# A change to a kernel

A Trainium2 kernel in raw Bass. Each change is traced through the code before it is run; then its result is given, and at the end why.

## The inputs

From the reference program:

~~~python
kernel_name = 'mk_macaron_d2_jaxref_r8_988ce7'
~~~

The reference program's inputs, by name, type and shape:

~~~text
L0_attn_x: float32 [4, 512, 128]
L0_attn_Wq: float32 [128, 128]
L0_attn_bq: float32 [128]
L0_attn_Wk: float32 [128, 128]
L0_attn_bk: float32 [128]
L0_attn_Wv: float32 [128, 128]
L0_attn_bv: float32 [128]
L0_attn_Wo: float32 [128, 128]
L0_attn_bo: float32 [128]
L0_attn_phase: float32 [16, 3]
L0_attn_threshold: float32 []
L0_attn_temperature: float32 []
L0_ffn_wqkv: float32 [2, 128, 1536]
L0_ffn_q_scale: float32 [2, 64]
L0_ffn_k_scale: float32 [2, 64]
L0_ffn_wo: float32 [2, 512, 128]
L0_ffn_ln_g: float32 [2, 128]
L0_ffn_ln_b: float32 [2, 128]
L0_ffn_w1: float32 [2, 128, 682]
L0_ffn_b1: float32 [2, 682]
L0_ffn_w2: float32 [2, 341, 128]
L0_ffn_b2: float32 [2, 128]
L1_attn_qkv_w: float32 [128, 384]
L1_attn_qkv_b: float32 [384]
L1_attn_qn_scale: float32 [8]
L1_attn_qn_bias: float32 [8]
L1_attn_kn_scale: float32 [8]
L1_attn_kn_bias: float32 [8]
L1_attn_ttt_gate: float32 [128, 512]
L1_attn_ttt_val: float32 [128, 512]
L1_attn_ttt_proj: float32 [512, 128]
L1_attn_proj_w: float32 [128, 128]
L1_attn_proj_b: float32 [128]
L1_ffn_ln_gamma: float32 [128]
L1_ffn_ln_beta: float32 [128]
L1_ffn_router_w: float32 [128, 8]
L1_ffn_gate_up_w: float32 [8, 128, 1024]
L1_ffn_down_w: float32 [8, 512, 128]
L1_ffn_shared_gate_up_w: float32 [128, 256]
L1_ffn_shared_down_w: float32 [128, 128]
~~~

## The kernel

This version passes the check below. Parts that the changes do not touch are left out, as marked.

~~~python
import numpy as np
import concourse.bass as bass
from concourse import mybir
from contextlib import ExitStack
F32 = mybir.dt.float32
BF16 = mybir.dt.bfloat16
F32R = mybir.dt.float32r
U32 = mybir.dt.uint32
I32 = mybir.dt.int32
ALU = mybir.AluOpType
ACT = mybir.ActivationFunctionType
AX = mybir.AxisListType
B, L, D = 4, 512, 128
P = 128
TPB = L // P
LN_EPS = 1e-5
DEPTH, HEADS, DH, WINDOW = 2, 8, 64, 64
INNER = HEADS * DH
QK_SCALE = 8.0
HID = 341
HCH = [(0, 128), (128, 128), (256, HID - 256)]
NCH = INNER // P
UNITS = 2 * TPB
NH, HD = 16, 8
SPLIT_Q = (0, 0, 1, 1, 0, 2)
SPLIT_K = (0, 1, 0, 1, 2, 0)
KS = HD * len(SPLIT_Q)
A_SCALE = float(1.0 / np.sqrt(HD))
MASK_CLAMP = 40.0
MF = 6
E, F, FS = 8, 512, 128
FCH = F // P
TH = 4 * D
LR, NS_ITERS, TTT_STEPS = 0.1, 5, 2
NS_A, NS_B, NS_C = 3.4445, -4.775, 2.0315
GRAD_SCALE = 2.0 / (B * L * D)
LS = 36
LN2 = float(np.log(2.0))
C_ID, C_ONES, C_BLK64, C_BLK8, C_MASK, C_IOTA, C_SEL = 0, 128, 256, 384, 512, 768, 800
C_N = C_SEL + E * 128
def shape_constants():
    c = np.zeros((P, C_N), np.float32)
    r = np.arange(P)
    c[:, C_ID:C_ID + P] = np.eye(P)
# ... lines 45 to 51 stand in the diff
    c[:, C_MASK + P:C_MASK + 2 * P] = np.where(ok, 0.0, -1e30)
    c[:, C_IOTA:C_IOTA + TPB * E] = np.tile(np.arange(E), TPB)
    for e in range(E):
        c[[e, 32 + e, 64 + e], C_SEL + e * P:C_SEL + (e + 1) * P] = 1.0
    return c
def rotary_tables():
    half = np.arange(0, DH, 2, dtype=np.float32)
    inv = (np.float32(1.0) / np.float32(10000.0) ** (half / np.float32(DH))).astype(np.float32)
    t = np.arange(L, dtype=np.float32)
    fr = (t[:, None] * inv[None]).astype(np.float32).astype(np.float64)
    base = (half + np.float32(0.4 * DH)) / np.float32(1.4 * DH)
    power = (t - L // 2) / np.float32(WINDOW // 2)
    sc = base[None].astype(np.float64) ** power[:, None].astype(np.float64)
    two = lambda a: np.concatenate([a, a], 1).T
    cos, sin, sc = two(np.cos(fr)), two(np.sin(fr)), two(sc)
    sign = np.where(np.arange(DH) < DH // 2, -1.0, 1.0)[:, None]
    tabs = [cos * sc * QK_SCALE, sign * sin * sc * QK_SCALE, cos / sc, sign * sin / sc]
    return np.stack([np.tile(a, (2, 1)) for a in tabs], 1).astype(np.float32)
def position_tables():
    pos = (np.arange(L, dtype=np.float32) / np.float32(L) * np.float32(2 * np.pi)).astype(np.float64)
    t = np.stack([np.sin(pos), np.cos(pos), np.sin(pos / 2), np.cos(pos / 2)])
    return np.tile(t[None], (NH, 1, 1)).astype(np.float32)
START = 1
def at(n, per, k=0):
    return n * per + k
def reuse(n, per, k, depth):
    return at(n, per, k - depth + 1 if k >= depth else 0)
def build(nc, I, out, stop=None):
    ctx = ExitStack()
    with ctx:
        sems = {}
        def s(name):
            if name not in sems:
                sems[name] = ctx.enter_context(nc.semaphore(name))
            return sems[name]
        def sb(name, shape, dt=F32):
            return ctx.enter_context(nc.sbuf_tensor(name, shape, dt))
        PS = ctx.enter_context(nc.psum_tensor("PS", [P, 8, 512], F32))
# ... lines 90 to 104 left out
        fcol = sb("fcol", [P, DEPTH, 16])
# ... lines 106 to 119 left out
        lnc, lnq, lnr, lnt = (sb(n, [P, L]) for n in ("ln_centered", "ln_square", "ln_rstd", "ln_scaled"))
# ... lines 121 to 163 left out
        def plain_wait(eng):
            eng.sem_inc(s("passed"), 1)
# ... lines 166 to 174 left out
        def ln_square(e):
            act = nc.scalar
            act.wait_ge(s("ln_centred"), START + e + 1)
            act.activation(lnq[:], lnc[:], ACT.Square).then_inc(s("ln_squared"), 1)
# ... lines 179 to 184 left out
        def ln_act(e, var_bank):
            ln_square(e)
# ... lines 187 to 191 left out
        def ln_scale(e, gamma, beta, dst, free=()):
            v = nc.vector
            v.wait_ge(s("ln_rstd_step"), START + at(e, 2, 2))
            v.scalar_tensor_tensor(lnt[:], lnc[:], gamma, lnr[:], ALU.mult, ALU.mult).then_inc(s("ln_scaled_done"), 1)
            v.wait_ge(s("ln_scaled_done"), START + e + 1)
            for name, count in free:
                v.wait_ge(s(name), START + count)
            v.tensor_scalar(dst, lnt[:], beta, None, ALU.add).then_inc(s("ln_done"), 1)
        def ln_dve(src, e, mean_bank, gamma, beta, dst, free=()):
            ln_centre(src, e, mean_bank)
            ln_scale(e, gamma, beta, dst, free)
# ... lines 203 to 208 left out
        h_hi, h_lo = carve([WINDOW + L], F32R), carve([WINDOW + L], F32R)
        wqkv_hi = carve([DEPTH, 3 * INNER], F32R)
        wswap_hi = carve([DEPTH, 2 * HEADS, 2, DH // 2], F32R)
        memory[0] = arena
        y = carve([B, L])
        t_sq = carve([2, L])
        start = taken[0]
        t_cos, t_sin, t_rot, t_rn = (carve([2, L]) for _ in range(4))
        end, taken[0] = taken[0], start
        gl = carve([2, L])
        hid = carve([3, L])
        assert taken[0] <= end
        taken[0] = end
        qs = carve([NCH, L])
        ks = carve([NCH, WINDOW + L])
        vs = carve([2, TPB, INNER])
        pr = carve([2, 4, P])
        pn = carve([2, 4, P])
        pT = carve([2, 4, P])
        nmax, psum_, pinv = (carve([2, 4]) for _ in range(3))
        oT = carve([NCH, L])
        h2 = carve([L])
        ln2 = carve([L])
        PIECES = 2 * NCH
        FIRST = 3
        def ffn_walk(eng, f, enter, project, normalise, project_values, step, tail):
            first = B * DEPTH * f
            enter(first, 0, 0, None)
            for j in range(PIECES + 1):
                if j < PIECES:
# ... lines 239 to 245 stand in the diff
                for u in range(PIECES + FIRST + 1):
                    step(N, u, nx)
                tail(N, layer, b, nx)
            for layer in range(DEPTH):
                with eng.Fori(0, B - 1) as b:
                    one(layer, b, (b + 1 + B * (DEPTH * f + layer), layer, b + 1))
                one(layer, B - 1, (B * (DEPTH * f + layer + 1), layer + 1, 0) if layer + 1 < DEPTH else None)
        def e_input(f, b, prologue):
            return first_ln[f"ffn{f}"] + (0 if prologue else 2 * b - 1)
        def e_hidden(f, layer, b):
            if layer == 0:
                return first_ln[f"ffn{f}"] + (2 * b + 2 if type(b) is not int else 2 * B - 1)
            return b + (first_ln[f"ffn{f}"] + 2 * B)
        def ffn_weights():
            return [(w[:, layer], hi[:, layer], lo[:, layer]) for layer in range(DEPTH)
                    for w, hi, lo in ((wqkv, wqkv_hi, wqkv_lo), (wswap, wswap_hi, wswap_lo))]
        FFN_SPLITS = 2 * DEPTH
        def ffn_pe(pe, f):
            pe.wait_ge(s("low_by_dve"), START + FFN_SPLITS * (f + 1))
            def enter(N, layer, b, part):
                if layer == 0:
                    e = e_input(f, b, part is None)
                    if part in (0, None):
                        ln_mean(xT[:, b, :], 5)
                    if part in (1, None):
                        ln_variance(e, 6)
            def project(N, layer, j):
                J = at(N, PIECES, j)
                if j == 0:
                    pe.wait_ge(s("h_ready"), START + at(N, 4, 4))
                pe.wait_ge(s("rot_products"), START + J)
                pe.wait_ge(s("qk_squared"), START + J)
                c = j // 2 + (NCH if j % 2 else 0)
                h = (h_hi[:, WINDOW:], h_lo[:, WINDOW:])
                w = tuple(a[:, layer, c * P:(c + 1) * P] for a in (wqkv_hi, wqkv_lo))
                product(pe, PS[:, 5, :], w, *h).then_inc(s("proj"), 1)
                w = tuple(a[:, layer, 2 * c:2 * c + 2, :, :].rearrange("p a b c -> p (a b c)") for a in (wswap_hi, wswap_lo))
                product(pe, PS[:, 6, :], w, *h).then_inc(s("proj"), 1)
            def normalise(N, j, fresh):
                J = at(N, PIECES, j)
                pe.wait_ge(s("qk_squared"), START + J + 1)
# ... lines 287 to 305 stand in the diff
                pe.matmul(PS[:, par, :], ident_b[:], mask_b[:].rearrange("p a b -> p (a b)"), start=True, stop=False,
                          skip_group_check=True)
                r = slice(DH * par, DH * par + DH)
# ... lines 309 to 316 stand in the diff
                if u >= 2:
                    pe.wait_ge(s("pT_ready"), START + at(N, UNITS, u - 1))
                for t in range(TPB):
                    tr = pe.transpose(PS[:, 2 + u % 2, t * P:(t + 1) * P], pn[:, u % 2, t, :], ident)
                tr.then_inc(s("pT_done"), 1)
            def values(N, u):
                c, par = u // 2, u % 2
                pe.wait_ge(s("pT_ready"), START + at(N, UNITS, u + 1))
                if u == 0:
                    pe.wait_ge(s("y_added"), START + at(N, 1))
                elif par == 0:
                    pe.wait_ge(s("oT_ready"), START + at(N, NCH, c))
                for t in range(TPB):
                    for w in range(2):
                        mm = pe.matmul(PS[DH * par:DH * par + DH, 4, t * P + w * WINDOW:t * P + (w + 1) * WINDOW],
                                       vs[:, 1 - w, t, u * DH:(u + 1) * DH], pT[:, par, t, w * WINDOW:(w + 1) * WINDOW],
                                       start=True, stop=True)
                mm.then_inc(s("pv_done"), 1)
            def step(N, u, nx):
                if nx and u == 0:
                    enter(*nx, 0)
                if u < UNITS:
                    scores(N, u)
                if nx:
                    if u == 0:
                        enter(*nx, 1)
                    if FIRST <= u < PIECES + FIRST:
                        project(nx[0], nx[1], u - FIRST)
                    if FIRST < u <= PIECES + FIRST:
                        normalise(nx[0], u - FIRST - 1, False)
                if 1 <= u <= UNITS:
                    turned(N, u - 1)
                if 2 <= u <= UNITS + 1:
                    values(N, u - 2)
            def tail(N, layer, b, nx):
                e = e_hidden(f, layer, b)
                def fill(*pieces):
                    for i in pieces if nx else ():
                        project_values(nx[0], nx[1], i)
                pe.wait_ge(s("oT_ready"), START + at(N, NCH, NCH))
# ... lines 357 to 368 stand in the diff
                        pe.wait_ge(s("hid_ready"), START + at(N, 3, c - 1))
                    pe.matmul(PS[0:n, 2 + c % 2, :], w1[:, layer, o:o + n], ln2[:], start=True, stop=True).then_inc(s("ffn_proj"), 1)
                    pe.matmul(PS[0:n, 5 + c % 2, :], w1[:, layer, HID + o:HID + o + n], ln2[:], start=True,
                              stop=True).then_inc(s("ffn_proj"), 1)
                for c, (o, n) in enumerate(HCH):
                    pe.wait_ge(s("hid_ready"), START + at(N, 3, c + 1))
                    mm = pe.matmul(PS[:, 4, :], w2[0:n, layer, c, :], hid[0:n, c, :], start=c == 0, stop=c == 2)
                mm.then_inc(s("ffn_out"), 1)
            ffn_walk(pe, f, enter, project, normalise, project_values, step, tail)
        def ffn_act(act, f):
            def enter(N, layer, b, part):
                e = e_input(f, b, part is None)
                if layer == 0 and part in (0, None):
                    ln_square(e)
                if layer == 0 and part in (1, None):
                    ln_rstd(e, 6)
                if part in (0, 1):
                    return
                if layer == 0:
# ... lines 388 to 394 stand in the diff
                act.wait_ge(s("rot_cos"), START + at(N, PIECES, j + 1))
                act.wait_ge(s("qk_sums"), START + reuse(N, PIECES, j, 2))
                act.activation(t_sq[:, j % 2, :], PS[:, 5, :], ACT.Square).then_inc(s("qk_squared"), 1)
            def normalise(N, j, fresh):
                J = at(N, PIECES, j)
                act.wait_ge(s("qk_sums"), START + J + 1)
                act.wait_ge(s("qk_rnorm"), START + reuse(N, PIECES, j, 2))
                act.wait_ge(s("qk_scaled"), START + reuse(N, PIECES, j, 2))
                act.activation(t_rn[:, j % 2, :], PS[:, 7, :], ACT.Ln, bias=c_tiny, scale=2.0 ** LS).then_inc(s("qk_log"), 1)
                act.wait_ge(s("qk_log"), START + J + 1)
                act.activation(t_rn[:, j % 2, :], t_rn[:, j % 2, :], ACT.Exp, bias=c_norm, scale=-0.5).then_inc(s("qk_rnorm"), 1)
            def project_values(N, layer, i):
# ... lines 407 to 414 stand in the diff
                if u < UNITS:
                    act.wait_ge(s("nmax_ready"), START + at(N, UNITS, u + 1))
                    act.wait_ge(s("p_normed"), START + reuse(N, UNITS, u, 2))
                    for t in range(TPB):
                        act.activation(pr[:, u % 2, t, :], PS[:, u % 2, t * P:(t + 1) * P], ACT.Exp,
                                       bias=nmax[:, u % 2, t:t + 1],
                                       accum_out=psum_[:, u % 2, t:t + 1]).then_inc(s("p_exp"), 1)
                if nx:
                    if u < 2:
                        enter(*nx, u + 1)
                    if FIRST <= u < PIECES + FIRST:
                        project(nx[0], nx[1], u - FIRST)
                    if FIRST < u <= PIECES + FIRST:
                        normalise(nx[0], u - FIRST - 1, False)
                if u >= 3 and u % 2 and u <= UNITS + 1:
                    c = (u - 3) // 2
                    act.wait_ge(s("pv_done"), START + at(N, UNITS, 2 * c + 2))
                    if c == 0:
                        act.wait_ge(s("wo_ready"), START + at(N, 1))
                    act.activation(oT[:, c, :], PS[:, 4, :], ACT.Copy).then_inc(s("oT_ready"), 1)
            def tail(N, layer, b, nx):
                e = e_hidden(f, layer, b)
                def fill(i):
                    if nx:
                        project_values(nx[0], nx[1], i)
                fill(0)
# ... lines 441 to 451 stand in the diff
                    act.activation(gl[0:n, c % 2, :], PS[0:n, 5 + c % 2, :], ACT.Gelu,
                                   bias=fcol[0:n, layer, 10 + c:11 + c]).then_inc(s("gelu_ready"), 1)
                act.preload_act_table_set("natural_log_exp_and_others")
            act.preload_act_table_set("natural_log_exp_and_others")
            if f:
                act.wait_ge(s("ffn_loaded"), START + 80)
            for w, hi, _ in ffn_weights():
                act.activation(hi, w, ACT.Copy).then_inc(s("weights_high"), 1)
            ffn_walk(act, f, enter, project, normalise, project_values, step, tail)
        def ffn_dve(v, f):
            def enter(N, layer, b, part):
                e = e_input(f, b, part is None)
                if layer == 0 and part in (0, None):
                    ln_centre(xT[:, b, :], e, 5)
                if part in (0, 1):
                    return
                if layer == 0:
                    ln_scale(e, c_one, c_zero, y[:, b, :])
# ... lines 470 to 476 stand in the diff
                v.tensor_tensor(h_lo[0:64, WINDOW:], y[0:64, b, :], h_hi[0:64, WINDOW:].bitcast(F32),
                                ALU.subtract).then_inc(s("h_ready"), 1)
                v.tensor_tensor(h_lo[64:128, WINDOW + 1:WINDOW + L], y[64:128, b, 0:L - 1],
                                h_hi[64:128, WINDOW + 1:WINDOW + L].bitcast(F32), ALU.subtract).then_inc(s("h_ready"), 1)
            def project(N, layer, j):
                tab = 2 * (j % 2)
                v.wait_ge(s("qk_rotated"), START + reuse(N, PIECES, j, 2))
                v.wait_ge(s("proj"), START + at(N, 2 * PIECES, 2 * j + 1))
                v.tensor_tensor(t_cos[:, j % 2, :], PS[:, 5, :], rot[:, layer, tab, :], ALU.mult).then_inc(s("rot_cos"), 1)
                v.wait_ge(s("proj"), START + at(N, 2 * PIECES, 2 * j + 2))
                v.tensor_tensor(t_sin[:, j % 2, :], PS[:, 6, :], rot[:, layer, tab + 1, :],
                                ALU.mult).then_inc(s("rot_products"), 1)
            def normalise(N, j, fresh):
                J, c = at(N, PIECES, j), j // 2
                v.wait_ge(s("qk_rotated"), START + J + 1)
                v.wait_ge(s("qk_rnorm"), START + J + 1)
                if not fresh:
                    v.wait_ge(s("scores_ready"), START + at(N, UNITS, 2 * c + 2 - UNITS))
                dst = qs[:, c, :] if j % 2 == 0 else ks[:, c, WINDOW:]
                v.scalar_tensor_tensor(dst, t_rn[:, j % 2, :], 1e12, t_rot[:, j % 2, :], ALU.min,
                                       ALU.mult).then_inc(s("qk_scaled"), 1)
            def project_values(N, layer, i):
# ... lines 499 to 506 stand in the diff
                if u < UNITS:
                    v.wait_ge(s("scores_ready"), START + at(N, UNITS, u + 1))
                    v.wait_ge(s("p_exp"), START + at(N, TPB * UNITS, TPB * (u - 1) if u >= 2 else 0))
                    v.tensor_reduce(nmax[:, u % 2, :], PS[:, u % 2, :].rearrange("p (a b) -> p a b", a=TPB), AX.X,
                                    ALU.max, negate=True).then_inc(s("nmax_ready"), 1)
                if nx:
                    if FIRST <= u < PIECES + FIRST:
                        project(nx[0], nx[1], u - FIRST)
                if u < UNITS:
                    v.wait_ge(s("p_exp"), START + at(N, TPB * UNITS, TPB * u + TPB))
                    v.wait_ge(s("p_normed"), START + reuse(N, UNITS, u, 2))
                    v.reciprocal(pinv[:, u % 2, :], psum_[:, u % 2, :]).then_inc(s("pinv_ready"), 1)
                if 1 <= u <= UNITS:
                    w = u - 1
                    v.wait_ge(s("pT_done"), START + at(N, UNITS, w + 1))
                    v.wait_ge(s("pv_done"), START + reuse(N, UNITS, w, 2))
                    v.tensor_copy(pT[:, w % 2, :, :].rearrange("p a b -> p (a b)"), PS[:, 2 + w % 2, :]).then_inc(s("pT_ready"), 1)
                if nx and u == 1:
                    enter(*nx, 2)
                if nx and FIRST < u <= PIECES + FIRST:
                    normalise(nx[0], u - FIRST - 1, False)
            def tail(N, layer, b, nx):
                e = e_hidden(f, layer, b)
                def fill(i):
                    if nx:
                        project_values(nx[0], nx[1], i)
                v.wait_ge(s("wo_ready"), START + at(N, 1, 1))
                v.tensor_tensor(y[:, b, :], y[:, b, :], PS[:, 2, :], ALU.add).then_inc(s("wo_added"), 1)
                v.wait_ge(s("wo_added"), START + at(N, 1, 1))
                plain_wait(v)
                v.tensor_copy(h2[0:64], y[0:64, b, :]).then_inc(s("h2_ready"), 1)
# ... lines 538 to 547 stand in the diff
                                           gl[0:n, c % 2, :], ALU.add, ALU.mult).then_inc(s("hid_ready"), 1)
                v.wait_ge(s("ffn_out"), START + at(N, 1, 1))
                v.scalar_tensor_tensor(y[:, b, :], PS[:, 4, :], fcol[:, layer, 6:7], y[:, b, :], ALU.add,
                                       ALU.add).then_inc(s("y_added"), 1)
                if layer == DEPTH - 1:
                    v.wait_ge(s("y_added"), START + at(N, 1, 1))
                    v.scalar_tensor_tensor(xT[:, b, :], y[:, b, :], 0.5, xT[:, b, :], ALU.mult, ALU.add).then_inc(s("x_ready"), 1)
            if f:
                v.wait_ge(s("ffn_loaded"), START + 80)
            for k, (w, hi, lo) in enumerate(ffn_weights()):
                v.wait_ge(s("weights_high"), START + FFN_SPLITS * f + k + 1)
                v.tensor_tensor(lo, w, hi.bitcast(F32), ALU.subtract).then_inc(s("low_by_dve"), 1)
            ffn_walk(v, f, enter, project, normalise, project_values, step, tail)
        def ffn_pool(g, f):
            def project(N, layer, j):
                g.wait_ge(s("rot_cos"), START + at(N, PIECES, j + 1))
                g.wait_ge(s("rot_products"), START + at(N, PIECES, j + 1))
                g.wait_ge(s("qk_scaled"), START + reuse(N, PIECES, j, 2))
                g.tensor_tensor(t_rot[:, j % 2, :], t_cos[:, j % 2, :], t_sin[:, j % 2, :], ALU.add).then_inc(s("qk_rotated"), 1)
            def step(N, u, nx):
                if nx and FIRST <= u < PIECES + FIRST:
                    project(nx[0], nx[1], u - FIRST)
                if u < UNITS:
                    g.wait_ge(s("pinv_ready"), START + at(N, UNITS, u + 1))
# ... lines 572 to 591 stand in the diff
        m_k = carve([MF, L])
        m_t = carve([6, L])
        ang, turns, ang_f, sc = (carve([8]) for _ in range(4))
        turns_i = turns.bitcast(I32)
        phase = carve([8])
        def load_sync(sp):
            sp.dma_start(phase[0:NH, :], I["phase"]).then_inc(s("phase_loaded"), 16)
            sp.dma_start(pos[0:NH, :, :], I["pos"]).then_inc(s("phase_loaded"), 16)
            for name, dst in (("acol", acol), ("aw", aw), ("bv_row", bv_row)):
                sp.dma_start(dst[:], I[name]).then_inc(s("attn_loaded"), 16)
            for name, dst in (("xT", xT[:]), ("con", con[:]), ("fcol", fcol[:]), ("wqkv", wqkv), ("wswap", wswap)):
                sp.dma_start(dst, I[name]).then_inc(s("first_loads"), 16)
            for layer in range(DEPTH):
                sp.dma_start(rot[:, layer, :, :], I["rot"]).then_inc(s("first_loads"), 16)
            sp.dma_start(wo, I["wo"]).then_inc(s("ffn_loaded"), 16)
            sp.dma_start(w1, I["w1"]).then_inc(s("ffn_loaded"), 16)
            sp.dma_start(w2, I["w2"]).then_inc(s("ffn_loaded"), 16)
            sp.wait_ge(s("mask_rows"), START + 2)
            sp.dma_start(mq_dram.rearrange("h f n -> h (f n)"), m_q[0:NH].rearrange("p a b -> p (a b)")).then_inc(s("mask_stored"), 16)
            sp.dma_start(mk_dram.rearrange("h f n -> h (f n)"), m_k[0:NH].rearrange("p a b -> p (a b)")).then_inc(s("mask_stored"), 16)
            for name, dst in (("sgu", sgu), ("sdn", sdn), ("rw", rw), ("mcol", mcol)):
                sp.dma_start(dst[:], I[name]).then_inc(s("late_loads"), 16)
            for name, dst in (("tqkv", tqkv), ("tcol", tcol), ("th_g", th_g), ("th_v", th_v), ("th_pT", th_pT),
                              ("th_p", th_p), ("tpw", tpw)):
                sp.dma_start(dst[:], I[name]).then_inc(s("late_loads"), 16)
        def load_experts(sp, m):
            sp.wait_ge(s("x_ready"), START + x_of("ttt" if m else "moe0"))
            for e in range(E):
                sp.dma_start(gu[:, e, :], I["gu"][:, e, :]).then_inc(s(f"experts{e // 4}_loaded"), 16)
                sp.dma_start(dn[:, e, :, :], I["dn"][:, e, :, :]).then_inc(s(f"experts{e // 4}_loaded"), 16)
        def load_dve(v):
# ... lines 623 to 634 left out
            for layer in range(DEPTH):
                for i in range(4):
                    v.tensor_scalar(rot[:, layer, i, :], rot[:, layer, i, :], fcol[:, layer, i:i + 1], None,
# ... lines 638 to 831 left out
        def nothing(i, st):
# ... lines 833 to 870 left out
        def attn_act(act):
# ... lines 872 to 888 left out
            def values(i, st):
# ... lines 890 to 893 left out
                act.activation(o_sb[:, hp, b, :], PS[:, 6, 0:P], ACT.Copy).then_inc(s("o_copied"), 1)
            act.preload_act_table_set("natural_log_exp_and_others")
            stepping(act, scored, quarter, values, nothing)
        def attn_dve(v):
# ... lines 898 to 910 left out
            def turned(i, st):
                hp, b = st // B, st % B
                v.wait_ge(s("a_pv"), START + at(i, STEPS, st))
                if b == 0:
                    h = i * HEADS_PER_PASS + hp
                    plain_wait(v)
# ... lines 917 to 921 left out
            stepping(v, scored, quarter, nothing, turned)
# ... lines 923 to 993 left out
        def split_high(act, m):
            for k, e in enumerate(SPLIT_ORDER):
                if e < E and e % 4 == 0:
                    act.wait_ge(s(f"experts{e // 4}_loaded"), START + 128 * (m + 1))
                for w, hi, _ in split_weights(e):
                    act.activation(hi, w, ACT.Copy).then_inc(s("weights_high"), 1)
# ... lines 1000 to 1071 left out
        def moe_act(act, m):
            act.wait_ge(s("x_ready"), START + x_of(f"moe{m}"))
            def ahead(b, part):
                e = b + first_ln[f"moe{m}"]
                if part == 0:
                    ln_square(e)
# ... lines 1078 to 1083 left out
            def take_input(b):
                act.wait_ge(s("moe_proj"), START + at(b + B * m, 2 * NMC))
                act.wait_ge(s("ln_done"), START + b + first_ln[f"moe{m}"] + 1)
                plain_wait(act)
                act.activation(m_hi, m_next, ACT.Copy).then_inc(s("moe_input"), 1)
            def one(b, last):
                n = b + B * m
                for k in range(NMC + LAG + 1):
# ... lines 1092 to 1097 left out
                    if 1 <= k <= NMC:
# ... lines 1099 to 1101 left out
                        act.activation(mh_hi[:, j % HIDDEN, :], mh[:, j % 3, :], ACT.Copy).then_inc(s("hidden_high"), 1)
                    if k == NMC + 1 and not last:
                        take_input(b + 1)
                    if k > LAG and MOE_CHUNKS[k - LAG - 1][1] == 1:
# ... lines 1106 to 1108 left out
                        act.activation(cb[:, e % 2, :], PS[:, 6, :], ACT.Copy).then_inc(s("cb_ready"), 1)
# ... lines 1110 to 1117 left out
        def moe_dve(v, m):
            v.wait_ge(s("x_ready"), START + x_of(f"moe{m}"))
            def ahead(b, part):
# ... lines 1121 to 1131 left out
                elif part == 1:
                    ln_scale(e, mcol[:, 0:1], mcol[:, 1:2], m_next, free=[("moe_input", at(n, 2))])
# ... lines 1134 to 1143 left out
                elif part < 8:
                    t = part - 4
                    plain_wait(v)
                    then(v.max(tops[:, t, :], lg[:, 2, t, :]))
                    plain_wait(v)
# ... lines 1149 to 1223 left out
        def moe_pool(g, m):
            g.memset(comb3[0:96, :].bitcast(F32), 0.0).then_inc(s("comb3_zero"), 1)
            split_low(g, "low_by_pool", SPLIT_ORDER[-POOL_EXPERTS:], m)
            with g.Fori(0, B) as b:
                n = b + B * m
                for k in range(NMC + LAG + 1):
# ... lines 1230 to 1235 left out
                    if (k - LAG - 1) % FCH == 0 and 0 <= e < E:
                        g.wait_ge(s("moe_weighted"), START + at(n, E + 1, e + 1))
                        g.wait_ge(s("moe_acc"), START + at(n, E, e))
                        if e == 0:
                            plain_wait(g)
# ... lines 1241 to 1294 left out
        def ttt_proj_act(act):
# ... lines 1296 to 1299 left out
            def one(b, last):
                e = b + first_ln["ttt"]
                for i in range(3):
# ... lines 1303 to 1305 left out
                    plain_wait(act)
# ... lines 1307 to 1316 left out
                if not last:
                    ln_square(e + 1)
# ... lines 1319 to 1325 left out
        def ttt_proj_dve(v):
# ... lines 1327 to 1331 left out
            def one(b, last):
# ... lines 1333 to 1344 left out
                if not last:
                    ln_scale(e + 1, c_one, c_zero, t_xn, free=[("t_proj", at(b, 4, 3))])
                v.wait_ge(s("k_transposed"), START + at(b, 1, 1))
                plain_wait(v)
# ... lines 1349 to 1408 left out
        def grad_act(act, step):
            with act.Fori(0, B) as b:
                n = b + B * step
                for t in range(TPB + 1):
# ... lines 1413 to 1417 left out
                    if t >= 1:
# ... lines 1419 to 1421 left out
                        act.activation(hT[:, :, (t - 1) * P:t * P], PS[:, 4, :].rearrange("p (a b) -> p a b", a=4),
                                       ACT.Copy).then_inc(s("hT_ready"), 1)
                act.wait_ge(s("dp_turned"), START + n + 1)
                act.wait_ge(s("grads"), START + at(n, 2))
                act.activation(dp_tok.rearrange("p a b -> p (a b)"), PS[:, 4, :], ACT.Copy).then_inc(s("dp_tok_ready"), 1)
# ... lines 1427 to 1460 left out
        def grad_pool(g, step):
            with g.Fori(0, B) as b:
# ... lines 1463 to 1465 left out
                plain_wait(g)
# ... lines 1467 to 1475 left out
                plain_wait(g)
# ... lines 1477 to 1507 left out
        def ns_act(act, step):
# ... lines 1509 to 1519 left out
            for j in range(3):
                act.wait_ge(s("ns_T0"), START + v3 + j + 1)
                act.activation(XT[j].rearrange("p a b -> p (a b)"), PS[:, 3 + j, :], ACT.Copy).then_inc(s("ns_T0_copied"), 1)
            with act.Fori(0, NS_ITERS) as it:
                n = it + NS_ITERS * step
                for j in range(3):
                    act.wait_ge(s("ns_A"), START + at(n, 3, j + 1))
                    act.activation(A_s[j], PS[:, j, 0:P], ACT.Copy).then_inc(s("ns_A_copied"), 1)
                for j in range(3):
                    act.wait_ge(s("ns_XTB"), START + at(n, 3, j + 1))
                    act.activation(XT[j].rearrange("p a b -> p (a b)"), PS[:, 6 + j % 2, :], ACT.Copy).then_inc(s("ns_XT"), 1)
# ... lines 1531 to 1577 left out
        def apply_act(act):
            with act.Fori(0, B) as b:
# ... lines 1580 to 1585 left out
                act.activation(dp, PS[:, 4, :], ACT.Copy).then_inc(s("q_down_copied"), 1)
# ... lines 1587 to 1592 left out
                        v.wait_ge(s("q_down"), START + b)
                    v.tensor_tensor(hT[:, c, :], sg[:, c % 2, :], PS[:, 2 + c % 2, :], ALU.mult).then_inc(s("q_hidden"), 1)
                v.wait_ge(s("q_out"), START + b + 1)
                v.scalar_tensor_tensor(xT[:, b, :], PS[:, 5, :], tcol[:, 7:8], xT[:, b, :], ALU.add, ALU.add).then_inc(s("x_ready"), 1)
        block = ctx.enter_context(nc.Block())
        run = STAGES[1:]
        @block.sync
        def _(sp):
            load_sync(sp)
            if "ffn1" in run:
                sp.wait_ge(s("x_ready"), START + x_of("attn"))
                sp.dma_start(wqkv, I["wqkv"]).then_inc(s("ffn_loaded"), 16)
                sp.dma_start(wswap, I["wswap"]).then_inc(s("ffn_loaded"), 16)
            if "attn" in run:
                attn_proj_sync(sp)
                attn_sync(sp)
            for m in range(2):
                if f"moe{m}" in run:
                    load_experts(sp, m)
            sp.wait_ge(s("x_ready"), START + B * len(STAGES))
            sp.dma_start(out, xT[:]).then_inc(s("out_stored"), 16)
            sp.wait_ge(s("out_stored"), START + 16)
            sp.wait_ge(s("mask_stored"), START + 32)
        @block.tensor
        def _(pe):
            pe.wait_ge(s("consts"), START + 7)
            for st in run:
                if st[:3] == "ffn":
# ... lines 1621 to 1627 stand in the diff
                    attn_pe(pe)
                    attn_out_pe(pe)
                elif st[:3] == "moe":
                    pe.wait_ge(s("comb3_zero"), START + int(st[3]) + 1)
                    moe_pe(pe, int(st[3]))
                else:
                    ttt_proj_pe(pe)
                    for step in range(TTT_STEPS):
                        grad_pe(pe, step)
                        ns_pe(pe, step)
                    apply_pe(pe)
        @block.scalar
        def _(act):
            load_act(act)
            for st in run:
# ... lines 1643 to 1649 stand in the diff
                    attn_act(act)
                elif st[:3] == "moe":
                    moe_act(act, int(st[3]))
                else:
                    ttt_proj_act(act)
                    for step in range(TTT_STEPS):
                        grad_act(act, step)
                        ns_act(act, step)
                    apply_act(act)
        @block.vector
        def _(v):
            load_dve(v)
            v.wait_ge(s("rot_scaled"), START + 8)
            for st in run:
                if st[:3] == "ffn":
# ... lines 1665 to 1671 stand in the diff
                    attn_dve(v)
                    attn_out_dve(v)
                elif st[:3] == "moe":
                    v.wait_ge(s("late_loads"), START + 176)
                    v.wait_ge(s("comb3_zero"), START + int(st[3]) + 1)
                    moe_dve(v, int(st[3]))
                else:
                    ttt_proj_dve(v)
                    for step in range(TTT_STEPS):
                        grad_dve(v, step)
                        ns_dve(v, step)
                    apply_dve(v)
        @block.gpsimd
        def _(g):
            for name in sorted(sems):
                g.sem_inc(sems[name], START)
            for st in run:
                g.wait_ge(s("x_ready"), START + x_of(st))
                if st[:3] == "ffn":
                    f = int(st[3])
                    ffn_zero_pads(g, f)
                    ffn_pool(g, f)
                elif st == "attn":
                    attn_pool(g)
                elif st[:3] == "moe":
                    moe_pool(g, int(st[3]))
                else:
                    for step in range(TTT_STEPS):
                        grad_pool(g, step)
def _layouts(i):
    f = lambda a: np.ascontiguousarray(np.asarray(a))
    cols = lambda *v: f(np.stack(v, -1))
    two = lambda a: np.concatenate([a, a], -1)
# ... lines 1705 to 1712 left out
    qs, ks = g["L0_ffn_q_scale"], g["L0_ffn_k_scale"]
    fc = np.zeros((P, DEPTH, 16), wqkv.dtype)
    vecs = [two(qs), two(swap(qs)), two(ks), two(swap(ks)), g["L0_ffn_ln_g"], g["L0_ffn_ln_b"], g["L0_ffn_b2"]]
# ... lines 1716 to 1730 left out
    return {
# ... lines 1732 to 1737 left out
        "w2": f(w2), "fcol": fc,
# ... lines 1739 to 1759 left out
~~~

## The check

Each version is built for the chip and then run in the instruction-level simulator with its race detector on. The run must end, and the outputs must be finite and agree with the reference within bounds. A version can fail by a data race, a semaphore race, a deadlock, NaN or inf, wrong values, a read of memory that it has not written, or a refusal by the build. The simulator fills memory that was never written with NaN and refuses most reads of bytes that still belong to an earlier tile.

## Change 1, to the kernel above

~~~diff
--- before.py
+++ after.py
@@ -45,7 +45,8 @@
     c[:, C_ONES:C_ONES + P] = 1.0
     c[:, C_BLK64:C_BLK64 + P] = (r[:, None] // DH == r[None] // DH)
     c[:, C_BLK8:C_BLK8 + P] = (r[:, None] // HD == r[None] // HD)
-    i, j = r[:, None] % WINDOW, r[None]
+    i = r[:, None] % WINDOW
+    j = np.where(r[:, None] < WINDOW, (r[None] + WINDOW) % P, r[None])
     ok = (j >= i) & (j <= i + WINDOW)
     first = ok & ((r[:, None] >= WINDOW) | (j >= WINDOW))
     c[:, C_MASK:C_MASK + P] = np.where(first, 0.0, -1e30)
@@ -239,7 +240,7 @@
                     project(first, 0, j)
                 if j:
                     normalise(first, j - 1, f == 0)
-            for i in range(2 * TPB):
+            for i in range(TPB):
                 project_values(first, 0, i)
             def one(layer, b, nx):
                 N = b + B * (DEPTH * f + layer)
@@ -287,19 +288,18 @@
                 pe.wait_ge(s("qk_log"), START + J)
                 pe.matmul(PS[:, 7, :], blk64, t_sq[:, j % 2, :], start=True, stop=True).then_inc(s("qk_sums"), 1)
             def project_values(N, layer, i):
-                off = WINDOW + (i % TPB) * P if i < TPB else (i % TPB) * P
+                off = WINDOW + i * P
                 if i == 0:
                     pe.wait_ge(s("p_exp"), START + at(N, TPB * UNITS))
                 if i >= 2:
-                    pe.wait_ge(s("v_act" if i % 2 == 0 else "v_dve"), START + at(N, TPB, i // 2))
+                    pe.wait_ge(s("v_act" if i % 2 == 0 else "v_dve"), START + at(N, TPB // 2, i // 2))
                 product(pe, PS[:, i % 2, :], (h_hi[:, off:off + P], h_lo[:, off:off + P]), wqkv_hi[:, layer, 2 * INNER:],
                         wqkv_lo[:, layer, 2 * INNER:]).then_inc(s("v_proj"), 1)
             def scores(N, u):
                 c, par = u // 2, u % 2
                 if u == 0:
                     pe.wait_ge(s("qk_scaled"), START + at(N, PIECES, PIECES))
-                    pe.wait_ge(s("v_act"), START + at(N, TPB, TPB))
-                    pe.wait_ge(s("v_dve"), START + at(N, TPB, TPB))
+                    pe.wait_ge(s("v_shifted"), START + at(N, 2 * TPB - 1, 2 * TPB - 1))
                     pe.wait_ge(s("hid_ready"), START + at(N, 3))
                 if u >= 2:
                     pe.wait_ge(s("p_exp"), START + at(N, TPB * UNITS, TPB * (u - 1)))
@@ -309,8 +309,11 @@
                 for t in range(TPB):
                     for w in range(2):
                         a = t * P + w * WINDOW
+                        keys = ks[r, c, a:a + 2 * WINDOW]
+                        if w == 0:
+                            keys = keys.rearrange("p (a b) -> p a b", a=2)[:, ::-1, :]
                         mm = pe.matmul(PS[w * WINDOW:(w + 1) * WINDOW, par, t * P:(t + 1) * P], qs[r, c, a:a + WINDOW],
-                                       ks[r, c, a:a + 2 * WINDOW], start=False, stop=True, skip_group_check=True)
+                                       keys, start=False, stop=True, skip_group_check=True)
                 mm.then_inc(s("scores_ready"), 1)
             def turned(N, u):
                 pe.wait_ge(s("p_normed"), START + at(N, UNITS, u + 1))
@@ -357,12 +360,12 @@
                 for c in range(NCH):
                     mm = pe.matmul(PS[:, 2, :], wo[:, layer, c, :], oT[:, c, :], start=c == 0, stop=c == NCH - 1)
                 mm.then_inc(s("wo_ready"), 1)
-                fill(0, 1, 2)
+                fill(0)
                 pe.wait_ge(s("h2_ready"), START + at(N, 2, 2))
                 ln_mean(h2[:], 3)
-                fill(3, 4)
+                fill(1)
                 ln_variance(e, 4)
-                fill(5, 6, 7)
+                fill(2, 3)
                 pe.wait_ge(s("ln_done"), START + e + 1)
                 for c, (o, n) in enumerate(HCH):
                     if c >= 2:
@@ -388,7 +391,7 @@
                     act.wait_ge(s("ln_done"), START + e + 1)
                 else:
                     act.wait_ge(s("y_added"), START + at(N, 1, -3))
-                act.wait_ge(s("v_proj"), START + at(N, 2 * TPB))
+                act.wait_ge(s("v_proj"), START + at(N, TPB))
                 plain_wait(act)
                 act.activation(h_hi[64:128, WINDOW + 1:WINDOW + L], y[64:128, b, 0:L - 1], ACT.Copy).then_inc(s("h_ready"), 1)
             def project(N, layer, j):
@@ -407,8 +410,8 @@
                 if i % 2 == 0:
                     if i == 0:
                         act.wait_ge(s("pv_done"), START + at(N, UNITS))
-                    act.wait_ge(s("v_proj"), START + at(N, 2 * TPB, i + 1))
-                    act.activation(vs[:, i // TPB, i % TPB, :], PS[:, 0, :], ACT.Copy).then_inc(s("v_act"), 1)
+                    act.wait_ge(s("v_proj"), START + at(N, TPB, i + 1))
+                    act.activation(vs[:, 0, i, :], PS[:, 0, :], ACT.Copy).then_inc(s("v_act"), 1)
             def step(N, u, nx):
                 if nx and u == 0:
                     enter(*nx, 0)
@@ -441,11 +444,9 @@
                 act.wait_ge(s("wo_added"), START + at(N, 1, 1))
                 plain_wait(act)
                 act.activation(h2[64:128, 1:L], y[64:128, b, 0:L - 1], ACT.Copy).then_inc(s("h2_ready"), 1)
+                ln_square(e)
                 fill(2)
-                ln_square(e)
-                fill(4)
                 ln_rstd(e, 4)
-                fill(6)
                 for c, (o, n) in enumerate(HCH):
                     act.wait_ge(s("ffn_proj"), START + at(N, 6, 2 * c + 2))
                     act.wait_ge(s("hid_ready"), START + reuse(N, 3, c, 2))
@@ -470,7 +471,7 @@
                     v.wait_ge(s("ln_done"), START + e + 1)
                 else:
                     v.wait_ge(s("y_added"), START + at(N, 1, -3))
-                v.wait_ge(s("v_proj"), START + at(N, 2 * TPB))
+                v.wait_ge(s("v_proj"), START + at(N, TPB))
                 plain_wait(v)
                 v.tensor_copy(h_hi[0:64, WINDOW:], y[0:64, b, :]).then_inc(s("h_ready"), 1)
                 v.wait_ge(s("h_ready"), START + at(N, 4, 2))
@@ -499,8 +500,8 @@
                 if i % 2:
                     if i == 1:
                         v.wait_ge(s("pv_done"), START + at(N, UNITS))
-                    v.wait_ge(s("v_proj"), START + at(N, 2 * TPB, i + 1))
-                    v.tensor_copy(vs[:, i // TPB, i % TPB, :], PS[:, 1, :]).then_inc(s("v_dve"), 1)
+                    v.wait_ge(s("v_proj"), START + at(N, TPB, i + 1))
+                    v.tensor_copy(vs[:, 0, i, :], PS[:, 1, :]).then_inc(s("v_dve"), 1)
             def step(N, u, nx):
                 if nx and u == 0:
                     enter(*nx, 0)
@@ -538,10 +539,8 @@
                 fill(1)
                 v.wait_ge(s("h2_ready"), START + at(N, 2, 2))
                 ln_centre(h2[:], e, 3)
+                ln_scale(e, fcol[:, layer, 4:5], fcol[:, layer, 5:6], ln2)
                 fill(3)
-                fill(5)
-                ln_scale(e, fcol[:, layer, 4:5], fcol[:, layer, 5:6], ln2)
-                fill(7)
                 for c, (o, n) in enumerate(HCH):
                     v.wait_ge(s("gelu_ready"), START + at(N, 3, c + 1))
                     v.scalar_tensor_tensor(hid[0:n, c, :], PS[0:n, 2 + c % 2, :], fcol[0:n, layer, 7 + c:8 + c],
@@ -572,20 +571,42 @@
                     g.wait_ge(s("pT_done"), START + reuse(N, UNITS, u, 2))
                     g.tensor_tensor(pn[:, u % 2, :, :], pr[:, u % 2, :, :],
                                     pinv[:, u % 2, :].unsqueeze(2).broadcast_to([P, TPB, P]), ALU.mult).then_inc(s("p_normed"), 1)
+            def project_values(N, layer, i):
+                V = at(N, 2 * TPB - 1)
+                if i == 0:
+                    g.wait_ge(s("pv_done"), START + at(N, UNITS))
+                    g.wait_ge(s("p_normed"), START + at(N, UNITS))
+                else:
+                    g.wait_ge(s("v_shifted"), START + V + 2 * i)
+                g.wait_ge(s("v_dve" if i % 2 else "v_act"), START + at(N, TPB // 2, i // 2 + 1))
+                plain_wait(g)
+                g.tensor_copy(vs[0:WINDOW, 1, i, :], vs[0:WINDOW, 0, i, :]).then_inc(s("v_shifted"), 1)
+                if i < TPB - 1:
+                    g.wait_ge(s("v_shifted"), START + V + 2 * i + 1)
+                    plain_wait(g)
+                    g.tensor_copy(vs[WINDOW:P, 1, i + 1, :], vs[WINDOW:P, 0, i, :]).then_inc(s("v_shifted"), 1)
+                else:
+                    g.wait_ge(s("v_shifted"), START + V + 2 * TPB - 1)
+            def tail(N, layer, b, nx):
+                for i in range(TPB) if nx else ():
+                    project_values(nx[0], nx[1], i)
             def nothing(*_):
                 pass
-            ffn_walk(g, f, nothing, project, nothing, nothing, step, nothing)
+            ffn_walk(g, f, nothing, project, nothing, project_values, step, tail)
         def ffn_zero_pads(g, f):
             g.wait_ge(s("x_ready"), START + x_of(f"ffn{f}"))
             if f == 0:
                 g.wait_ge(s("mask_stored"), START + 32)
             zeros = t_sq[:, 0, 0:WINDOW + 1]
             g.memset(zeros, 0.0).then_inc(s("pads_zero"), 1)
-            g.wait_ge(s("pads_zero"), START + 5 * f + 1)
+            g.wait_ge(s("pads_zero"), START + 6 * f + 1)
             for h in (h_hi, h_lo):
                 g.tensor_copy(h[:, 0:WINDOW + 1], zeros).then_inc(s("pads_zero"), 1)
             g.memset(ks[:, :, 0:WINDOW], 0.0).then_inc(s("pads_zero"), 1)
             g.memset(h2[:, 0:1], 0.0).then_inc(s("pads_zero"), 1)
+            g.wait_ge(s("pads_zero"), START + 6 * f + 5)
+            g.memset(vs[WINDOW:P, 1, 0, :], 0.0).then_inc(s("pads_zero"), 1)
+            g.wait_ge(s("pads_zero"), START + 6 * f + 6)
         stage_memory()
         pos = carve([4, L])
         m_q = carve([MF, L])
@@ -1621,7 +1642,7 @@
                     f = int(st[3])
                     pe.wait_ge(s("x_ready"), START + x_of(st))
                     pe.wait_ge(s("ffn_loaded"), START + 48)
-                    pe.wait_ge(s("pads_zero"), START + 5 * (f + 1))
+                    pe.wait_ge(s("pads_zero"), START + 6 * (f + 1))
                     ffn_pe(pe, f)
                 elif st == "attn":
                     attn_proj_pe(pe)
@@ -1643,7 +1664,7 @@
                 if st[:3] == "ffn":
                     f = int(st[3])
                     act.wait_ge(s("x_ready"), START + x_of(st))
-                    act.wait_ge(s("pads_zero"), START + 5 * (f + 1))
+                    act.wait_ge(s("pads_zero"), START + 6 * (f + 1))
                     ffn_act(act, f)
                 elif st == "attn":
                     attn_proj_act(act)
@@ -1665,7 +1686,7 @@
                     f = int(st[3])
                     v.wait_ge(s("x_ready"), START + x_of(st))
                     v.wait_ge(s("mask_stored"), START + 32)
-                    v.wait_ge(s("pads_zero"), START + 5 * (f + 1))
+                    v.wait_ge(s("pads_zero"), START + 6 * (f + 1))
                     ffn_dve(v, f)
                 elif st == "attn":
                     attn_proj_dve(v)
~~~

### Trace

1. Hunks in order.
 - `shape_constants`: `j` becomes `(128,128)`; mask columns for rows below 64 rotate by 64.
 - Walk prologue: `range(2 * TPB)` becomes `range(TPB)`, 4 value pieces.
 - PE `project_values`: `off`, and per-N stride of `v_act`/`v_dve` 4 -> 2; banks 0/1.
 - PE `scores`: waits on `v_act`, `v_dve` replaced by `v_shifted`; `keys` for w=0 becomes a reversed 3-D view of `ks`.
 - PE tail: fills 0 / 1 / 2,3. ACT and DVE enter: `v_proj` stride 8 -> 4. ACT/DVE `project_values`: write `vs[:, 0, i, :]`. ACT tail: fills 0, 2. DVE tail: fills 1, 3.
 - Pool: new `project_values` and `tail`, copying `vs` half 0 to half 1.
 - is followed by the pads: one more memset, `vs[WINDOW:P, 1, 0, :]`; `pads_zero` 5 -> 6 per stage, in the waits of PE, ACT, DVE and the Pool itself.

2. Layout of half 1. Half 0 slot i comes from `off = WINDOW + i*P`, tokens 128i..128i+127. The Pool puts tokens 128i..128i+63 in partitions 0-63 of half 1 slot i, and tokens 128i+64..128i+127 in partitions 64-127 of slot i+1. So slot t holds [128t..128t+63, 128t-64..128t-1]. Old half 1 held the two blocks the other way round. Do the scores match? For w=0, `a = 128t`; `ks` columns a..a+127 are tokens 128t-64..128t+63 (64 columns of padding in front). With the `a=2` axis reversed, columns 0-63 are tokens 128t..128t+63 and 64-127 the earlier block. The transpose puts the key column on the partition, and `values` multiplies `vs[:, 1 - w, t]` with w=0 -> half 1. The orders agree. w=1 uses half 0 and unreversed keys, as before.

3. Mask. For row r<64 the column c stands for window index `(c + 64) % 128`: c=0 -> 64, c=64 -> 0. `ok` uses this `j` with `i=r`. `first` demands `j >= 64` for r<64, so at t=0 the columns 64-127 (the padding) are masked. Rows 64 and up keep `j = c`. Broadcast shapes are (128,1) against (128,128), which the assignment into 128 columns takes. How `mask_b` is built lies in omitted lines, but its per-tile use of 128 columns is not changed.

4. Slot 0, partitions 64-127 of half 1: never written by the copies, since `i + 1` is at least 1. Their probabilities are zero, yet 0 times NaN would be NaN. The new memset writes them once per ffn stage. PE waits `pads_zero` 6(f+1). Count: zeros 1, two `h` pads 3, `ks` 4, `h2` 5, `vs` 6. For f=1 the first wait is 6+1=7 after the sixth of f=0. The memset follows `x_ready` and, for f=0, `mask_stored`. `vs` starts at 4L+2L+8L+4L+4.5L = 11520 words after `y`, so at least that far after the arena start. If the mask stage starts there too, its pos, m_q, m_k, m_t and 40 small words end at 11304. For f=1, the previous stage is gated by `x_ready`, the same gate as the existing `ks` memset. Closed by the printed waits.

5. `v_act`/`v_dve` values. ACT copies i=0,2 and DVE i=1,3, two each per N. PE i=2 waits `v_act` 2N+1, i=3 waits `v_dve` 2N+1. Pool waits at i=0,1,2,3: v_act 2N+1, v_dve 2N+1, v_act 2N+2, v_dve 2N+2. `v_proj` is 4 per N; ACT i=2 waits 4N+3, DVE i=3 waits 4N+4. At f=1, N=8: 16 and 32, what eight rounds of f=0 leave (N=0..7). The enters wait 4N, so all value matmuls of the preceding round have read `h_hi` before it changes.

6. `v_shifted`. Increments per N: 2+2+2+1 = 7 = 2*TPB-1. With V=7N: copy, wait V+1, copy; i=1 waits V+2, copy, wait V+3, copy; i=2 V+4, V+5; i=3 V+6, one copy, final wait V+7. One engine increments, each copy after the previous one has completed, so no increments can swap. This also covers the Q7 cores' lack of a barrier that the Trainium skill's GPSIMD reference warns of; the copies stay in their own partitions in any case. PE waits 7N+7. At N=8, V=56, matching eight rounds.

7. Do the removed `v_act` and `v_dve` waits in `scores` leave a race? PE needs vs half 0 and banks 0/1 free of ACT/DVE readers. `v_shifted` = 7N+7 comes after the Pool observed v_act 2N+2 and v_dve 2N+2, so both last copies are complete. Both the SBUF writes and the bank reads are ordered through the Pool.

8. Overwrites of `vs` for the next N. The ACT i=0, DVE i=1 and Pool i=0 pieces all wait `pv_done` 8(N+1). Those matmuls came after PE's `v_shifted` wait, so the Pool's reads of half 0 for N are complete before ACT or DVE writes it again. Later pieces follow on the same engines after those waits. Slot by slot within one N, the Pool reads slot i only after its writer's increment.

9. Deadlock in the tails, middle trip. PE: wo, v0, wait `h2_ready`, ln_mean, v1, ln_variance, v2, v3, wait `ln_done`. ACT: copy v0, h2 half, ln_square, copy v2, ln_rstd. DVE: y, h2 half, copy v1, ln_centre, ln_scale, copy v3.
 - v1 needs h2 from ACT and DVE; both precede their later waits. ln_centre needs the mean, issued before v1. The variance needs ln_square, which precedes ACT's v2.
 - v2 on PE needs ACT's v0; v3 needs DVE's v1. ln_rstd needs the variance, issued before v2. `ln_done` needs ln_rstd, after ACT's v2, whose matmul PE has issued. DVE's v3 matmul is issued before PE waits for `ln_done`.
 - The Pool tail waits only for these copies and `pv_done`; its step work for N is already issued. PE's next `scores` waits for the Pool. No cycle.
 - Last trip: `nx` is None, every fill and the Pool loop are empty. Prologue: Pool waits 8*first on `pv_done` and `p_normed`, already reached.

10. Banks. Value projections use 0 and 1, ln 3 and 4, ffn 2,3,4,5,6. The mean in bank 3 is read by ln_centre before `ln_done`, so chunk c=1 is ordered. Removed fills carried no wait for any other bank or for `gl`/`hid`.

11. New semaphore name. The Pool adds START to every name in `sems` at the time its block is traced. `s("v_shifted")` is first made in PE's `scores`, in the tensor block traced earlier, so it is included. Had only the Pool named it, it would miss the offset.

12. Operand legality. Pool copies and memset are SBUF to SBUF, on partitions 0-63 or 64-127, F32. `keys` is `[64, 2, 64]` with steps -64 and 1; partitions still come from dim 0. The Trainium skill's SBUF page reports reads with a backward step as working on VectorE, in another dtype; for a matmul's moving operand with a negative step of this kind it does not say. The output is `[64, 128]` while `keys` has two free dims of 2 and 64: 128 elements both. Whether the builder accepts the reversed slice and the unequal rank stays open on the printed lines; nothing printed forbids it.

13. Weighing. Layout, mask, counts and order all close. The riskiest new access is PE's read of half 1 written by the Pool, closed by `pe.wait_ge(s("v_shifted"), START + at(N, 2 * TPB - 1, 2 * TPB - 1))` and the pads memset. The remaining doubt is a build refusal of the reversed view. The forecast is a pass.

Verdict before the run: it passes the check (chance of passing: 82 in 100).

### Result

The version passed the check. It also gave the right result on a Trainium2 chip.

## Why change 1 passed

A near version failed with a data race:

~~~text
RaceCondition: Serialization hazard (Pool instruction with Q7 core 4 writing SBUF partitions 64-79 then Pool instruction with Q7 core 0 writing SBUF partitions 64-79): the earlier instruction is Pool instruction #9 and engine Pool is only synchronized with Pool instructions through #5 when the current instruction issues; two Q7 cores both reading, or both writing, the same 16 SBUF partitions at the same time can corrupt data and hang the Pool engine (seen on trn2 hardware). Make the Pool engine wait for the earlier instruction's completion before it issues the current one.
Earlier instruction:
[cut]
~~~

From that version to this one:

~~~diff
--- before.py
+++ after.py
@@ -300,5 +300,5 @@
                 if u == 0:
                     pe.wait_ge(s("qk_scaled"), START + at(N, PIECES, PIECES))
-                    pe.wait_ge(s("v_shifted"), START + at(N, TPB, TPB))
+                    pe.wait_ge(s("v_shifted"), START + at(N, 2 * TPB - 1, 2 * TPB - 1))
                     pe.wait_ge(s("hid_ready"), START + at(N, 3))
                 if u >= 2:
@@ -573,13 +573,19 @@
                                     pinv[:, u % 2, :].unsqueeze(2).broadcast_to([P, TPB, P]), ALU.mult).then_inc(s("p_normed"), 1)
             def project_values(N, layer, i):
+                V = at(N, 2 * TPB - 1)
                 if i == 0:
                     g.wait_ge(s("pv_done"), START + at(N, UNITS))
+                    g.wait_ge(s("p_normed"), START + at(N, UNITS))
+                else:
+                    g.wait_ge(s("v_shifted"), START + V + 2 * i)
                 g.wait_ge(s("v_dve" if i % 2 else "v_act"), START + at(N, TPB // 2, i // 2 + 1))
                 plain_wait(g)
-                lower = g.tensor_copy(vs[0:WINDOW, 1, i, :], vs[0:WINDOW, 0, i, :])
+                g.tensor_copy(vs[0:WINDOW, 1, i, :], vs[0:WINDOW, 0, i, :]).then_inc(s("v_shifted"), 1)
                 if i < TPB - 1:
+                    g.wait_ge(s("v_shifted"), START + V + 2 * i + 1)
+                    plain_wait(g)
                     g.tensor_copy(vs[WINDOW:P, 1, i + 1, :], vs[WINDOW:P, 0, i, :]).then_inc(s("v_shifted"), 1)
                 else:
-                    lower.then_inc(s("v_shifted"), 1)
+                    g.wait_ge(s("v_shifted"), START + V + 2 * TPB - 1)
             def tail(N, layer, b, nx):
                 for i in range(TPB) if nx else ():
@@ -599,5 +605,7 @@
             g.memset(ks[:, :, 0:WINDOW], 0.0).then_inc(s("pads_zero"), 1)
             g.memset(h2[:, 0:1], 0.0).then_inc(s("pads_zero"), 1)
+            g.wait_ge(s("pads_zero"), START + 6 * f + 5)
             g.memset(vs[WINDOW:P, 1, 0, :], 0.0).then_inc(s("pads_zero"), 1)
+            g.wait_ge(s("pads_zero"), START + 6 * f + 6)
         stage_memory()
         pos = carve([4, L])
~~~

The deciding rule comes from the message: two Q7 cores must not both read, or both write, the same 16 SBUF partitions unless the Pool engine has waited for the earlier instruction's completion in between. Cores count from the operand's start partition. A full-height write such as `g.memset(h2[:, 0:1], 0.0)` gives partitions 64-79 to core 4, while `g.memset(vs[WINDOW:P, 1, 0, :], 0.0)` starts at 64 and gives them to core 0. Different columns do not help.

The near version lacked `g.wait_ge(s("pads_zero"), START + 6 * f + 5)`. Its last Pool wait there covered only the `zeros` memset. Four full-height writes follow that memset, which fits "#9" against "through #5". The message is cut, so the pair is likely the `h2` memset and the `vs` memset. The lower copy starts at 0 and is 64 partitions high, so it never uses core 4.

The other switches of start partition are also closed. Between lower and upper copy stands the wait for `V + 2 * i + 1`. After the last copy `V + 2 * TPB - 1` comes before any full-height add or multiply, and `6 * f + 6` does the same after the pads. A version missing only one of these waits was not run.

The trace in hindsight. The forecast was right. The layout, mask, count and cycle checks in steps 2 to 9 support it, but the place where the near version broke was not examined. Step 6 is false in treating the core barrier as idle because "the copies stay in their own partitions in any case": an operand starting at 64 gives partitions 64-79 to core 0, a full-height one to core 4. Step 4 counted the pads without the Pool's own waits at 6f+5 and 6f+6. Step 9 is false in "waits only for these copies and `pv_done`": the tail also waits for `p_normed` and `v_shifted`; no cycle results. Step 12 left the reversed `keys` view open; the build and the chip run settle it. Step 3 left `mask_b` to omitted lines, and step 4 assumed the arena start.

To carry over. When a change adds Pool instructions whose operands start at partition 64 beside ones that start at 0, work out which Q7 core takes each 16 partitions and look for a Pool wait that covers the earlier instruction at every switch between the two starts, pads and memsets included.
